# two gated cross-attention layers, each with a mixture-of-experts feed-forward stage

A Trainium2 kernel in Tile, and a series of changes to it. Each change is traced through the code, then its result is given.

The kernel handles two batches of 256 queries per group and overlaps the first attention of one group (`front`) with the remaining layers of the group before it (`back`). Both stages are Python generators that yield cost estimates, and `together` always advances the stage with the smaller share of its total, which fixes the code order. TensorE makes projections, scores and transposes into PSUM, ScalarE evacuates the transposes and the query and key projections and evaluates the activation functions, VectorE evacuates the scores and does reductions and residual updates, and GpSimd does normalising multiplies and bias adds. Pools share slots by tag: `sp` score tiles fill four PSUM banks, `mm` tiles fill the other four, and `aT`, `ex`, `xn` and `t4` tiles rotate in SBUF. Tile derives the waits for tile accesses and slot releases.

## The inputs

The reference program's inputs, by name, type and shape:

~~~text
x: float32 [64, 256, 256]
ctx_1024: float32 [64, 120, 256]
g_xattn: float32 [2]
g_ffn: float32 [2]
L0_xattn_Wq: float32 [1024, 256]
L0_xattn_Wk: float32 [1024, 256]
L0_xattn_Wv: float32 [1024, 256]
L0_xattn_Wo: float32 [256, 1024]
L0_xattn_bo: float32 [256]
L0_ffn_gate_w: float32 [256, 8]
L0_ffn_gate_b: float32 [8]
L0_ffn_expert_w: float32 [8, 256, 256]
L0_ffn_expert_b: float32 [8, 256]
L1_xattn_wq: float32 [256, 256]
L1_xattn_bq: float32 [256]
L1_xattn_wk: float32 [256, 256]
L1_xattn_bk: float32 [256]
L1_xattn_wv: float32 [256, 256]
L1_xattn_bv: float32 [256]
L1_xattn_wo: float32 [256, 256]
L1_xattn_bo: float32 [256]
L1_ffn_router_indices: int32 [512, 2]
L1_ffn_routing_weights: float32 [512, 8]
L1_ffn_gate_up_proj: float32 [8, 256, 512]
L1_ffn_gate_up_proj_bias: float32 [8, 512]
L1_ffn_down_proj: float32 [8, 256, 256]
L1_ffn_down_proj_bias: float32 [8, 256]
~~~

## The kernel

This version passes the check below.

~~~python
from contextlib import ExitStack
from itertools import product
import concourse.bass as bass
import concourse.tile as tile
from concourse import mybir
from concourse.masks import make_identity
from concourse._compat import with_exitstack
F32 = mybir.dt.float32
I32 = mybir.dt.int32
AF = mybir.ActivationFunctionType
ALU = mybir.AluOpType
AX = mybir.AxisListType
P = 128
D = 256
NQ = 256
NK = 120
NB = 2
NT = NB * NQ // P
TOK = NB * NQ
CTX = NB * NK
H0, D0 = 16, 64
H1, D1 = 16, 16
NC0 = H0 * D0 // P
NE = 8
VW = 2 * D1
EPS = 1e-5
THRESHOLD = 0.1
ALPHA = 1.702
LIMIT = 7.0
@with_exitstack
def kernel_body(
    ctx: ExitStack,
    tc: tile.TileContext,
    x,
    ctxT,
    g,
    wqT0,
    wkT0,
    wvT0,
    woT0,
    bo0,
    gate_w,
    gate_b,
    expert_w,
    expert_b,
    wq1,
    bq1,
    wk1,
    bk1,
    wv1,
    bv1,
    wo1,
    bo1,
    ridx,
    rw,
    gu_w,
    gu_b,
    dn_w,
    dn_b,
    out,
    n_groups,
):
    nc = tc.nc
    PSUM = bass.MemoryType.PSUM
    const = ctx.enter_context(tc.tile_pool(name="const", bufs=1))
    wp = ctx.enter_context(tc.tile_pool(name="weights", bufs=1))
    xp = ctx.enter_context(tc.tile_pool(name="x", bufs=3))
    cp = ctx.enter_context(tc.tile_pool(name="ctx", bufs=3))
    lnp = ctx.enter_context(tc.tile_pool(name="ln", bufs=2))
    xnp = ctx.enter_context(tc.tile_pool(name="xn", bufs=1))
    t4 = ctx.enter_context(tc.tile_pool(name="t4", bufs=4))
    qp = ctx.enter_context(tc.tile_pool(name="q", bufs=2))
    kp = ctx.enter_context(tc.tile_pool(name="k", bufs=2))
    vp = ctx.enter_context(tc.tile_pool(name="v", bufs=2))
    exp_f = ctx.enter_context(tc.tile_pool(name="exp_f", bufs=4))
    exp_b = ctx.enter_context(tc.tile_pool(name="exp_b", bufs=4))
    atp = ctx.enter_context(tc.tile_pool(name="attnT", bufs=8))
    aop = ctx.enter_context(tc.tile_pool(name="ao", bufs=1))
    bdp = ctx.enter_context(tc.tile_pool(name="bd", bufs=2))
    sm = ctx.enter_context(tc.tile_pool(name="small", bufs=4))
    ps_s = ctx.enter_context(tc.tile_pool(name="ps_s", bufs=2, space=PSUM))
    ps_m = ctx.enter_context(tc.tile_pool(name="ps_m", bufs=4, space=PSUM))
    def mm_psum():
        return ps_m.tile([P, 512], F32, tag="mm", name="mm")
    def t_psum():
        return ps_m.tile([P, 512], F32, tag="mm", name="tp")
    xv = x.rearrange("(b p c) d -> p b (c d)", p=P, c=NQ // P)
    ov = out.rearrange("(b p c) d -> p b (c d)", p=P, c=NQ // P)
    ctxv = ctxT.rearrange("(k p) n -> p k n", p=P)
    def load_group(gi):
        xt = xp.tile([P, NT, D], F32, tag="x", name="xt")
        nc.sync.dma_start(
            out=xt.rearrange("p (b c) d -> p b (c d)", b=NB),
            in_=xv[:, gi * NB : (gi + 1) * NB, :],
        )
        ct = cp.tile([P, 2, CTX], F32, tag="ct", name="ct")
        nc.sync.dma_start(out=ct, in_=ctxv[:, :, gi * CTX : (gi + 1) * CTX])
        return xt, ct
    first = load_group(0)
    def weight(ap, name, k):
        n = ap.shape[-1]
        t = wp.tile([P, k, n], F32, tag=name, name=name)
        nc.sync.dma_start(out=t, in_=ap.rearrange("(k p) n -> p k n", p=P))
        return t
    def rows(ap, name):
        n = ap.shape[-1]
        t = const.tile([P, n], F32, tag=name, name=name)
        nc.sync.dma_start(out=t, in_=ap.partition_broadcast(P))
        return t
    def plain(ap, name, dtype=F32):
        t = const.tile(list(ap.shape), dtype, tag=name, name=name)
        nc.sync.dma_start(out=t, in_=ap)
        return t
    ident = const.tile([P, P], F32, tag="ident", name="ident")
    make_identity(nc, ident)
    mhalf = const.tile([P, NT], F32, tag="mhalf", name="mhalf")
    nc.gpsimd.memset(mhalf, -0.5)
    wk0_s = weight(wkT0, "wk0", 2)
    wv0_s = weight(wvT0, "wv0", 2)
    wq0_s = weight(wqT0, "wq0", 2)
    g_s = rows(g, "g")
    bo0_s = rows(bo0, "bo0")
    wo0_s = weight(woT0, "wo0", NC0)
    gw_s = weight(gate_w, "gw", 2)
    gb_s = rows(gate_b, "gb")
    ew_s = wp.tile([P, 2, NE, D], F32, tag="ew", name="ew")
    for k in range(2):
        nc.sync.dma_start(
            out=ew_s[:, k], in_=expert_w[:, k * P : (k + 1) * P, :].rearrange("e p n -> p e n")
        )
    def padded(ap, name):
        t = const.tile([P, ap.shape[-1]], F32, tag=name, name=name)
        nc.gpsimd.memset(t, 0.0)
        nc.sync.dma_start(out=t[: ap.shape[0], :], in_=ap)
        return t
    eb_s = padded(expert_b, "eb")
    wT = const.tile([P, TOK], F32, tag="wT", name="wT")
    nc.gpsimd.memset(wT, 0.0)
    wq1_s = weight(wq1, "wq1", 2)
    wk1_s = weight(wk1, "wk1", 2)
    wv1_s = weight(wv1, "wv1", 2)
    wo1_s = weight(wo1, "wo1", 2)
    bq1_s = plain(bq1, "bq1")
    bk1_s = plain(bk1, "bk1")
    bv1_s = rows(bv1, "bv1")
    bo1_s = rows(bo1, "bo1")
    tg = const.tile([P, 4], F32, tag="tg", name="tg")
    nc.scalar.activation(tg, g_s, AF.Tanh)
    tg_x0, tg_x1, tg_f0, tg_f1 = (tg[:, i : i + 1] for i in range(4))
    nc.vector.tensor_scalar(bo0_s, bo0_s, tg_x0, None, ALU.mult)
    nc.vector.tensor_scalar(bo1_s, bo1_s, tg_x1, None, ALU.mult)
    hmask8 = const.tile([P, 8], F32, tag="hmask8", name="hmask8")
    nc.gpsimd.memset(hmask8, 1.0)
    nc.gpsimd.affine_select(
        out=hmask8, in_=hmask8, compare_op=ALU.is_ge, fill=0.0,
        base=0, pattern=[[-D1, 8]], channel_multiplier=1,
    )
    nc.gpsimd.affine_select(
        out=hmask8, in_=hmask8, compare_op=ALU.is_ge, fill=0.0,
        base=D1 - 1, pattern=[[D1, 8]], channel_multiplier=-1,
    )
    hmask = const.tile([P, 2], F32, tag="hmask", name="hmask")
    nc.gpsimd.tensor_tensor(hmask, hmask8[:, 0:2], hmask8[:, 2:4], ALU.add)
    nc.gpsimd.tensor_tensor(hmask, hmask, hmask8[:, 4:6], ALU.add)
    nc.gpsimd.tensor_tensor(hmask, hmask, hmask8[:, 6:8], ALU.add)
    vsp = []
    for i in range(2):
        t = const.tile([NK, NB, H1 // 2, 2 * VW], F32, tag=f"vsp{i}", name=f"vsp{i}")
        nc.gpsimd.memset(t, 0.0)
        vsp.append(t)
    def layernorm_T(xt):
        st = lnp.tile([P, NT, 6], F32, tag="st", name="st")
        mv = lnp.tile([P, NT, 2], F32, tag="mv", name="mv")
        for t in range(NT):
            nc.vector.bn_stats(out=st[:, t, :], in_=xt[:, t, :])
            nc.vector.bn_aggr(out=mv[:, t, :], in_=st[:, t, :])
        rstd = lnp.tile([P, NT], F32, tag="rstd", name="rstd")
        nc.gpsimd.tensor_scalar(rstd, mv[:, :, 1], EPS, None, ALU.add)
        nc.gpsimd.tensor_tensor(rstd, rstd, mhalf, ALU.pow)
        yield 0.5
        xn = xnp.tile([P, NT, D], F32, tag="xn", name="xn")
        for t in range(NT):
            nc.vector.tensor_scalar(
                xn[:, t, :], xt[:, t, :], mv[:, t, 0:1], rstd[:, t : t + 1],
                ALU.subtract, ALU.mult,
            )
        yield 0.5
        xnT = t4.tile([P, 2, TOK], F32, tag="t4", name="xnT")
        for k in range(2):
            tp = t_psum()
            for t in range(NT):
                nc.tensor.transpose(
                    tp[:, t * P : (t + 1) * P], xn[:, t, k * P : (k + 1) * P], ident
                )
            nc.scalar.copy(xnT[:, k, :], tp)
            yield 0.5
        return xnT
    def softmax(sp, scale, pool):
        sv = sp[:, :, : 4 * NK].rearrange("p j (c n) -> p j c n", n=NK)
        mx = sm.tile([P, 2, 4], F32, tag="mx", name="mx")
        nc.vector.tensor_reduce(mx, sv, AX.X, ALU.max)
        ex = pool.tile([P, 2, 4, NK], F32, tag="ex", name="ex")
        nc.vector.tensor_tensor(
            ex, sv, mx.unsqueeze(3).to_broadcast([P, 2, 4, NK]), ALU.subtract
        )
        nc.scalar.activation(ex, ex, AF.Exp, scale=scale)
        s = sm.tile([P, 2, 4], F32, tag="sum", name="sum")
        nc.vector.tensor_reduce(s, ex, AX.X, ALU.add)
        nc.vector.reciprocal(s, s)
        nc.gpsimd.tensor_tensor(
            ex, ex, s.unsqueeze(3).to_broadcast([P, 2, 4, NK]), ALU.mult
        )
        return ex
    def score_psum():
        return [ps_s.tile([P, 2, 512], F32, tag="sp", name="sp") for _ in range(2)]
    def transposed(blocks):
        tp = t_psum()
        for o, block in enumerate(blocks):
            nc.tensor.transpose(tp[:NK, o * P : (o + 1) * P], block, ident)
        aT = atp.tile([NK, 2, NQ], F32, tag="aT", name="aT")
        nc.scalar.copy(aT.rearrange("p j n -> p (j n)"), tp[:NK, :])
        return aT
    def project_out(xt, ts, aoT, w, n, gate):
        ps = mm_psum()
        for i in range(2):
            for c in range(n):
                nc.tensor.matmul(
                    ps[:, i * D : (i + 1) * D],
                    lhsT=aoT[:, c, i * P : (i + 1) * P],
                    rhs=w[:, c, :],
                    start=(c == 0),
                    stop=(c == n - 1),
                )
            if n > 2 and i == 0:
                yield 0.43 * n
        xs = xt[:, ts : ts + 2, :].rearrange("p t d -> p (t d)")
        nc.vector.scalar_tensor_tensor(xs, ps, gate, xs, ALU.mult, ALU.add)
        yield 0.43 * n
    def add_bias(xt, gated_bias):
        nc.gpsimd.tensor_tensor(
            xt, xt, gated_bias.unsqueeze(1).to_broadcast([P, NT, D]), ALU.add
        )
    def context0(ct):
        kT = kp.tile([P, NC0, CTX], F32, tag="kT", name="kT", bufs=1)
        for c2 in range(NC0 // 2):
            ps = mm_psum()
            for i in range(2):
                c = c2 * 2 + i
                for k in range(2):
                    nc.tensor.matmul(
                        ps[:, i * CTX : (i + 1) * CTX],
                        lhsT=wk0_s[:, k, c * P : (c + 1) * P],
                        rhs=ct[:, k, :],
                        start=(k == 0),
                        stop=(k == 1),
                    )
            nc.scalar.copy(
                kT[:, c2 * 2 : c2 * 2 + 2, :].rearrange("p c n -> p (c n)"), ps[:, : 2 * CTX]
            )
            yield 1.6
        vs = []
        for b in range(NB):
            v = vp.tile([NK, H0 * D0], F32, tag="v0", name="v0")
            for n in range(2):
                ps = mm_psum()
                for k in range(2):
                    nc.tensor.matmul(
                        ps[:NK, :],
                        lhsT=ct[:, k, b * NK : (b + 1) * NK],
                        rhs=wv0_s[:, k, n * 512 : (n + 1) * 512],
                        start=(k == 0),
                        stop=(k == 1),
                    )
                nc.scalar.copy(v[:, n * 512 : (n + 1) * 512], ps[:NK, :])
                yield 1.7
            vs.append(v)
        return kT, vs
    def attention0(xt, xnT, kT, vs):
        nch = NC0 // 2
        def queries(b, hf):
            qT = qp.tile([P, nch, NQ], F32, tag="qT", name="qT")
            for c2 in range(nch // 2):
                ps = mm_psum()
                for i in range(2):
                    c = hf * nch + c2 * 2 + i
                    for k in range(2):
                        nc.tensor.matmul(
                            ps[:, i * NQ : (i + 1) * NQ],
                            lhsT=wq0_s[:, k, c * P : (c + 1) * P],
                            rhs=xnT[:, k, b * NQ : (b + 1) * NQ],
                            start=(k == 0),
                            stop=(k == 1),
                        )
                nc.scalar.copy(
                    qT[:, c2 * 2 : c2 * 2 + 2, :].rearrange("p c n -> p (c n)"), ps
                )
                yield 1.7
            return qT
        def scores(b, hf, qT):
            sps = score_psum()
            for u in (1, 0):
                for i in range(2):
                    ci = u * 2 + i
                    for t, j in product(range(2), range(2)):
                        o = (t * 2 + i) * NK
                        r = slice(j * D0, (j + 1) * D0)
                        nc.tensor.matmul(
                            sps[u][:, j, o : o + NK],
                            lhsT=qT[r, ci, t * P : (t + 1) * P],
                            rhs=kT[r, hf * nch + ci, b * NK : (b + 1) * NK],
                            start=True,
                            stop=True,
                        )
            exs = {u: softmax(sps[u], D0**-0.5, exp_f) for u in (1, 0)}
            yield 1.8
            return exs
        def attend(b, hf, exs, aoT):
            aTs = {}
            for c in reversed(range(nch)):
                ex = exs[c // 2]
                aTs[c] = transposed(
                    [ex[:, j, t * 2 + c % 2, :] for j in range(2) for t in range(2)]
                )
                yield 0.45
            pss = [mm_psum() for _ in range(nch // 2)]
            for c in range(nch):
                for j in range(2):
                    h = 2 * (hf * nch + c) + j
                    nc.tensor.matmul(
                        pss[c // 2][j * D0 : (j + 1) * D0, c % 2 * NQ : (c % 2 + 1) * NQ],
                        lhsT=vs[b][:, h * D0 : (h + 1) * D0],
                        rhs=aTs[c][:, j, :],
                        start=True,
                        stop=True,
                    )
            for c2 in range(nch // 2):
                c = hf * nch + c2 * 2
                nc.scalar.copy(
                    aoT[:, c : c + 2, :], pss[c2].rearrange("p (i n) -> p i n", i=2)
                )
            yield 2.2
        def finish(b, hf, exs):
            yield from attend(b, hf, exs, aoT[b])
            if hf == 1:
                yield from project_out(xt, b * 2, aoT[b], wo0_s, NC0, tg_x0)
        add_bias(xt, bo0_s)
        aoT = {}
        before = None
        for b in range(NB):
            aoT[b] = aop.tile([P, NC0, NQ], F32, tag="ao0", name="ao0")
            for hf in range(2):
                qT = yield from queries(b, hf)
                exs = yield from scores(b, hf, qT)
                if before is not None:
                    yield from finish(*before)
                before = (b, hf, exs)
        yield from finish(*before)
    def add_weighted_bias(xt, w, bias):
        tp = t_psum()
        for t in range(NT):
            nc.tensor.transpose(tp[:NE, t * P : (t + 1) * P], w[:, t, :], ident)
        nc.scalar.copy(wT[:NE, :], tp[:NE, :])
        yield 0.5
        for tt in range(NT // 2):
            ps = mm_psum()
            for i in range(2):
                t = tt * 2 + i
                nc.tensor.matmul(
                    ps[:, i * D : (i + 1) * D],
                    lhsT=wT[:, t * P : (t + 1) * P],
                    rhs=bias,
                    start=True,
                    stop=True,
                )
            xs = xt[:, tt * 2 : tt * 2 + 2, :].rearrange("p t d -> p (t d)")
            nc.vector.tensor_tensor(xs, ps, xs, ALU.add)
            yield 0.9
    def ffn0(xt):
        xnT = yield from layernorm_T(xt)
        ps = mm_psum()
        for t in range(NT):
            for k in range(2):
                nc.tensor.matmul(
                    ps[:, t * NE : (t + 1) * NE],
                    lhsT=xnT[:, k, t * P : (t + 1) * P],
                    rhs=gw_s[:, k, :],
                    start=(k == 0),
                    stop=(k == 1),
                )
        full = [P, NT, NE]
        w = sm.tile(full, F32, tag="w", name="w")
        s = sm.tile([P, NT], F32, tag="ws", name="ws")
        z = sm.tile([P, NT], F32, tag="wz", name="wz")
        wide = s.unsqueeze(2).to_broadcast(full)
        nc.vector.tensor_tensor(
            w, ps[:, : NT * NE].rearrange("p (t e) -> p t e", t=NT),
            gb_s.unsqueeze(1).to_broadcast(full), ALU.add,
        )
        nc.vector.tensor_reduce(s, w, AX.X, ALU.max)
        nc.vector.tensor_tensor(w, w, wide, ALU.subtract)
        nc.scalar.activation(w, w, AF.Exp)
        yield 1.8
        nc.vector.tensor_reduce(s, w, AX.X, ALU.add)
        nc.vector.reciprocal(s, s)
        nc.vector.tensor_tensor(w, w, wide, ALU.mult)
        nc.vector.scalar_tensor_tensor(w, w, THRESHOLD, w, ALU.is_ge, ALU.mult)
        nc.vector.tensor_reduce(s, w, AX.X, ALU.add)
        nc.vector.tensor_scalar(z, s, 0.0, None, ALU.is_equal)
        nc.vector.tensor_tensor(s, s, z, ALU.add)
        nc.vector.reciprocal(s, s)
        nc.vector.tensor_tensor(w, w, wide, ALU.mult)
        nc.vector.tensor_scalar(w, w, tg_f0, None, ALU.mult)
        yield 1.0
        for t in range(NT):
            for e2 in range(NE // 2):
                ps = mm_psum()
                for k in range(2):
                    nc.tensor.matmul(
                        ps,
                        lhsT=xnT[:, k, t * P : (t + 1) * P],
                        rhs=ew_s[:, k, e2 * 2 : e2 * 2 + 2, :].rearrange("p e n -> p (e n)"),
                        start=(k == 0),
                        stop=(k == 1),
                    )
                for i in range(2):
                    e = e2 * 2 + i
                    nc.vector.scalar_tensor_tensor(
                        xt[:, t, :], ps[:, i * D : (i + 1) * D], w[:, t, e : e + 1],
                        xt[:, t, :], ALU.mult, ALU.add,
                    )
                yield 1.7
            if t == 0:
                yield from add_weighted_bias(xt, w, eb_s)
    def context1(ct, v):
        ps = mm_psum()
        for m in range(2):
            for k in range(2):
                nc.tensor.matmul(
                    ps[:, m * CTX : (m + 1) * CTX],
                    lhsT=wk1_s[:, k, m * P : (m + 1) * P],
                    rhs=ct[:, k, :],
                    start=(k == 0),
                    stop=(k == 1),
                )
        kT = kp.tile([P, 2, CTX], F32, tag="kT1", name="kT1", bufs=1)
        for m in range(2):
            nc.scalar.activation(
                kT[:, m, :], ps[:, m * CTX : (m + 1) * CTX], AF.Identity,
                bias=bk1_s[:, m : m + 1],
            )
        yield 1.6
        ps = mm_psum()
        for b in range(NB):
            for k in range(2):
                nc.tensor.matmul(
                    ps[:NK, b * D : (b + 1) * D],
                    lhsT=ct[:, k, b * NK : (b + 1) * NK],
                    rhs=wv1_s[:, k, :],
                    start=(k == 0),
                    stop=(k == 1),
                )
        pv = ps[:NK, :].rearrange("p (b r i d) -> p b r i d", b=NB, i=2, d=D1)
        bv = bv1_s[:NK, :].rearrange("p (r i d) -> p r i d", i=2, d=D1)
        for i in range(2):
            for b in range(NB):
                o = i * (VW + D1)
                nc.vector.tensor_tensor(
                    v[:, b, :, o : o + D1], pv[:, b, :, i, :], bv[:, :, i, :], ALU.add
                )
        yield 1.7
        return kT
    def attention1(xt, kT, v):
        xnT = yield from layernorm_T(xt)
        qT = t4.tile([P, 2, TOK], F32, tag="t4", name="qT1")
        for m in range(2):
            ps = mm_psum()
            for k in range(2):
                nc.tensor.matmul(
                    ps,
                    lhsT=wq1_s[:, k, m * P : (m + 1) * P],
                    rhs=xnT[:, k, :],
                    start=(k == 0),
                    stop=(k == 1),
                )
            nc.scalar.activation(qT[:, m, :], ps, AF.Identity, bias=bq1_s[:, m : m + 1])
            yield 1.7
        aoT = t4.tile([P, 2, TOK], F32, tag="t4", name="ao1")
        add_bias(xt, bo1_s)
        def scores(b, m):
            kbd = bdp.tile([P, 2, NK], F32, tag="kbd", name="kbd")
            nc.gpsimd.tensor_tensor(
                kbd,
                kT[:, m, b * NK : (b + 1) * NK].unsqueeze(1).to_broadcast([P, 2, NK]),
                hmask.unsqueeze(2).to_broadcast([P, 2, NK]),
                ALU.mult,
            )
            sps = score_psum()
            for t in range(2):
                o = b * NQ + t * P
                for r in range(4):
                    rows = slice(r * VW, (r + 1) * VW)
                    nc.tensor.matmul(
                        sps[r // 2][:, r % 2, t * 2 * NK : (t + 1) * 2 * NK],
                        lhsT=qT[rows, m, o : o + P],
                        rhs=kbd[rows].rearrange("p h n -> p (h n)"),
                        start=True,
                        stop=True,
                    )
            exs = [softmax(sp, D1**-0.5, exp_b) for sp in sps]
            yield 1.0
            return exs
        def attend(b, m, exs):
            aTs = []
            for r in range(4):
                ex = exs[r // 2]
                aTs.append(
                    transposed([ex[:, r % 2, t * 2 + i, :] for i in range(2) for t in range(2)])
                )
                yield 0.45
            ps = mm_psum()
            for i in range(2):
                for r in reversed(range(4)):
                    nc.tensor.matmul(
                        ps[r * VW : (r + 1) * VW, :NQ],
                        lhsT=v[:, b, m * 4 + r, i * VW : (i + 1) * VW],
                        rhs=aTs[r][:, i, :],
                        start=(i == 0),
                        stop=(i == 1),
                    )
            nc.scalar.copy(aoT[:, m, b * NQ : (b + 1) * NQ], ps[:, :NQ])
            yield 1.2
        def finish(b, m, exs):
            yield from attend(b, m, exs)
            if m == 1:
                yield from project_out(
                    xt, b * 2, aoT[:, :, b * NQ : (b + 1) * NQ], wo1_s, 2, tg_x1
                )
        before = None
        for b in range(NB):
            for m in range(2):
                exs = yield from scores(b, m)
                if before is not None:
                    yield from finish(*before)
                before = (b, m, exs)
        yield from finish(*before)
    def ffn1(xt):
        shape = [P, NT, NE]
        idx = sm.tile([P, NT, 2], I32, tag="idx", name="idx", bufs=1)
        rws = sm.tile(shape, F32, tag="rws", name="rws", bufs=1)
        for b in range(NB):
            tb = slice(b * NQ, (b + 1) * NQ)
            nc.sync.dma_start(
                out=idx[:, b * 2 : b * 2 + 2, :], in_=ridx[tb, :].rearrange("(p c) k -> p c k", p=P)
            )
            nc.sync.dma_start(
                out=rws[:, b * 2 : b * 2 + 2, :], in_=rw[tb, :].rearrange("(p c) e -> p c e", p=P)
            )
        gub_s = plain(gu_b, "gub")
        dnb_s = padded(dn_b, "dnb")
        lane_i = sm.tile([P, NE], I32, tag="lane_i", name="lane_i", bufs=1)
        nc.gpsimd.iota(lane_i, pattern=[[1, NE]], base=0, channel_multiplier=0)
        lane = sm.tile([P, NE], F32, tag="lane", name="lane", bufs=1)
        nc.vector.tensor_copy(lane, lane_i)
        idxf = sm.tile([P, NT, 2], F32, tag="idxf", name="idxf", bufs=1)
        nc.vector.tensor_copy(idxf, idx)
        w = sm.tile(shape, F32, tag="w1", name="w1", bufs=1)
        hit = sm.tile(shape, F32, tag="hit", name="hit", bufs=1)
        for k, o in enumerate((w, hit)):
            nc.vector.tensor_tensor(
                o, lane.unsqueeze(1).to_broadcast(shape),
                idxf[:, :, k : k + 1].to_broadcast(shape), ALU.is_equal,
            )
        nc.vector.tensor_tensor(w, w, hit, ALU.add)
        nc.vector.tensor_tensor(w, w, rws, ALU.mult)
        nc.vector.tensor_scalar(w, w, tg_f1, None, ALU.mult)
        xnT = yield from layernorm_T(xt)
        yield from add_weighted_bias(xt, w, dnb_s)
        for e in range(NE):
            gu = exp_b.tile([P, 2, 2, D], F32, tag="ex", name="gu")
            nc.sync.dma_start(out=gu, in_=gu_w[e].rearrange("(k p) s n -> p k s n", p=P))
            dn = cp.tile([P, 2, D], F32, tag="ct", name="dn")
            nc.sync.dma_start(out=dn, in_=dn_w[e].rearrange("(k p) n -> p k n", p=P))
            hT = t4.tile([P, 2, TOK], F32, tag="t4", name="hT")
            for m in range(2):
                pss = []
                for s in range(2):
                    ps = mm_psum()
                    for k in range(2):
                        nc.tensor.matmul(
                            ps,
                            lhsT=gu[:, k, s, m * P : (m + 1) * P],
                            rhs=xnT[:, k, :],
                            start=(k == 0),
                            stop=(k == 1),
                        )
                    pss.append(ps)
                gate = atp.tile([P, TOK], F32, tag="aT", name="gate")
                up = atp.tile([P, TOK], F32, tag="aT", name="up")
                sig = atp.tile([P, TOK], F32, tag="aT", name="sig")
                nc.vector.tensor_scalar(
                    gate, pss[0], gub_s[:, e, 0, m : m + 1], LIMIT, ALU.add, ALU.min
                )
                nc.vector.tensor_scalar(
                    up, pss[1], gub_s[:, e, 1, m : m + 1], LIMIT, ALU.add, ALU.min
                )
                nc.vector.tensor_scalar(up, up, -LIMIT, 1.0, ALU.max, ALU.add)
                nc.scalar.activation(sig, gate, AF.Sigmoid, scale=ALPHA)
                nc.vector.tensor_tensor(gate, gate, sig, ALU.mult)
                nc.vector.tensor_tensor(hT[:, m, :], up, gate, ALU.mult)
                yield 3.4
            for tt in range(NT // 2):
                ps = mm_psum()
                for i in range(2):
                    t = tt * 2 + i
                    for m in range(2):
                        nc.tensor.matmul(
                            ps[:, i * D : (i + 1) * D],
                            lhsT=hT[:, m, t * P : (t + 1) * P],
                            rhs=dn[:, m, :],
                            start=(m == 0),
                            stop=(m == 1),
                        )
                for i in range(2):
                    t = tt * 2 + i
                    nc.vector.scalar_tensor_tensor(
                        xt[:, t, :], ps[:, i * D : (i + 1) * D], w[:, t, e : e + 1],
                        xt[:, t, :], ALU.mult, ALU.add,
                    )
                yield 1.7
    def front(xt, ct):
        xnT = yield from layernorm_T(xt)
        kT, vs = yield from context0(ct)
        yield from attention0(xt, xnT, kT, vs)
    def back(gi, xt, ct):
        kT = yield from context1(ct, vsp[gi % 2])
        yield from ffn0(xt)
        yield from attention1(xt, kT, vsp[gi % 2])
        if gi == 0:
            yield from ffn1(xt)
        nc.sync.dma_start(
            out=ov[:, gi * NB : (gi + 1) * NB, :],
            in_=xt.rearrange("p (b c) d -> p b (c d)", b=NB),
        )
    def together(*stages):
        live = [[0.0, i, g, total] for i, (g, total) in enumerate(stages)]
        while live:
            s = min(live)
            try:
                s[0] += next(s[2]) / s[3]
            except StopIteration:
                live.remove(s)
    FRONT, BACK, FIRST = 66.0, 63.0, 105.0
    loaded = {0: first}
    for gi in range(n_groups + 1):
        stages = []
        if gi + 1 < n_groups:
            loaded[gi + 1] = load_group(gi + 1)
        if gi > 0:
            stages.append((back(gi - 1, *loaded.pop(gi - 1)), FIRST if gi == 1 else BACK))
        if gi < n_groups:
            stages.append((front(*loaded[gi]), FRONT))
        together(*stages)
def _laid_out(i):
    import numpy as np
    c = np.ascontiguousarray
    a = {k: np.asarray(v) for k, v in i.items()}
    def columns(v):
        return c(v.reshape(-1, P).T)
    gu = a["L1_ffn_gate_up_proj"]
    gub = a["L1_ffn_gate_up_proj_bias"]
    return {
        "x": c(a["x"].reshape(-1, D)),
        "ctxT": c(a["ctx_1024"].reshape(-1, D).T),
        "g": np.concatenate([a["g_xattn"], a["g_ffn"]]),
        "wqT0": c(a["L0_xattn_Wq"].T),
        "wkT0": c(a["L0_xattn_Wk"].T),
        "wvT0": c(a["L0_xattn_Wv"].T),
        "woT0": c(a["L0_xattn_Wo"].T),
        "bo0": c(a["L0_xattn_bo"]),
        "gate_w": c(a["L0_ffn_gate_w"]),
        "gate_b": c(a["L0_ffn_gate_b"]),
        "expert_w": c(a["L0_ffn_expert_w"]),
        "expert_b": c(a["L0_ffn_expert_b"]),
        "wq1": c(a["L1_xattn_wq"]),
        "bq1": columns(a["L1_xattn_bq"]),
        "wk1": c(a["L1_xattn_wk"]),
        "bk1": columns(a["L1_xattn_bk"]),
        "wv1": c(a["L1_xattn_wv"]),
        "bv1": c(a["L1_xattn_bv"]),
        "wo1": c(a["L1_xattn_wo"]),
        "bo1": c(a["L1_xattn_bo"]),
        "ridx": c(a["L1_ffn_router_indices"]),
        "rw": c(a["L1_ffn_routing_weights"]),
        "gu_w": c(gu.reshape(NE, D, D, 2).transpose(0, 1, 3, 2)),
        "gu_b": c(gub.reshape(NE, 2, P, 2).transpose(2, 0, 3, 1)),
        "dn_w": c(a["L1_ffn_down_proj"]),
        "dn_b": c(a["L1_ffn_down_proj_bias"]),
    }
def _program(arrays, n_tokens, n_groups):
    import concourse.bacc as bacc
    nc = bacc.Bacc("TRN2", target_bir_lowering=False, num_devices=1)
    args = [
        nc.dram_tensor(f"in_{k}", v.shape, mybir.dt.from_np(v.dtype), kind="ExternalInput").ap()
        for k, v in arrays.items()
    ]
    args.append(nc.dram_tensor("out_x", (n_tokens, D), F32, kind="ExternalOutput").ap())
    with tile.TileContext(nc) as tc:
        kernel_body(tc, *args, n_groups=n_groups)
    return nc
def kernel(**inputs):
    from concourse.bass_utils import run_bass_kernel_spmd
    arrays = _laid_out(inputs)
    n = arrays["x"].shape[0]
    nc = _program(arrays, n, n // TOK)
    r = run_bass_kernel_spmd(nc, [{f"in_{k}": v for k, v in arrays.items()}], core_ids=[0])
    return r.results[0]["out_x"].reshape(n // NQ, NQ, D)
~~~

## The check

Each version is built for the chip and then run in the instruction-level simulator with its race detector on. The run must end, and the outputs must be finite and agree with the reference within bounds. A version can fail by a data race (a PSUM bank conflict among them), a semaphore race, a deadlock, NaN or inf, wrong values, a read of memory that it has not written, or a refusal by the build. The simulator fills memory that was never written with NaN and refuses most reads of bytes that still belong to an earlier tile. Tile gives a tile its slot at its first write; tiles of one tag take their slots in the order in which the code first writes them, while other ready work may be reordered; a deadlock over slots is found when the kernel is built.

## Change 1, to the kernel above

This one passes the check and is taken as given; some later changes start from it.

~~~diff
--- before.py
+++ after.py
@@ -311,7 +311,7 @@
                             start=True,
                             stop=True,
                         )
-            exs = {u: softmax(sps[u], D0**-0.5, exp_f) for u in (1, 0)}
+            exs = {t: softmax(sps[t], D0**-0.5, exp_f) for t in (1, 0)}
             yield 1.8
             return exs
         def attend(b, hf, exs, aoT):
~~~

## Change 2, to the kernel above

~~~diff
--- before.py
+++ after.py
@@ -74,7 +74,7 @@
     vp = ctx.enter_context(tc.tile_pool(name="v", bufs=2))
     exp_f = ctx.enter_context(tc.tile_pool(name="exp_f", bufs=4))
     exp_b = ctx.enter_context(tc.tile_pool(name="exp_b", bufs=4))
-    atp = ctx.enter_context(tc.tile_pool(name="attnT", bufs=8))
+    atp = ctx.enter_context(tc.tile_pool(name="attnT", bufs=6))
     aop = ctx.enter_context(tc.tile_pool(name="ao", bufs=1))
     bdp = ctx.enter_context(tc.tile_pool(name="bd", bufs=2))
     sm = ctx.enter_context(tc.tile_pool(name="small", bufs=4))
~~~

The change lowers the slots of the `attnT` pool, which holds the `aT`, `gate`, `up` and `sig` tiles under one tag, from eight to six. Two things are to be checked: whether the `aT` tiles that both `attend` functions hold while `together` interleaves them can always get slots, and whether `gate`, `up` and `sig` in `ffn1` can get theirs beside the front stage's `aT` tiles.

In each `attend` the first matmul reads the `aT` written last, so four tiles stay held until the fourth exists. A circle needs all six slots held while neither function owns four. `together` advances the smaller cost share. Beside `FIRST`, front tiles of b = 0, hf = 1 start at 34.8, 35.25, 35.7 and 36.15 of 66, the fourth at 0.5477; back tiles of b = 1, m = 1 start at 0.5415, 0.5458, 0.5501 and 0.5544. Six slots hold four front and two back tiles. Two back `tp` tiles wait in PSUM, the other two `mm` slots take `pss`, and the front matmuls free slots. Beside `BACK` the fourth front tile (52.23/66 = 0.7914) likewise precedes the third back one (49.9/63 = 0.7921). Wherever else two such sets of four come close, one function's fourth tile is written before the other's first.

An `ffn1` step writes `gate`, `up` and `sig`, and its own VectorE multiplies read them last. Step e = 2, m = 1 starts at 88.82/105 = 0.8459, between the front's third tile (0.8452) and fourth (0.8520). Three plus three fill six, and those multiplies free slots for the fourth.

Verdict: it passes the check.

Result: the version passed the check.

## Change 3, on top of change 1

~~~diff
--- before.py
+++ after.py
@@ -1,5 +1,4 @@
 from contextlib import ExitStack
-from itertools import product
 import concourse.bass as bass
 import concourse.tile as tile
 from concourse import mybir
@@ -213,10 +212,12 @@
         return ex
     def score_psum():
         return [ps_s.tile([P, 2, 512], F32, tag="sp", name="sp") for _ in range(2)]
-    def transposed(blocks):
+    def transposed(exs, c):
         tp = t_psum()
-        for o, block in enumerate(blocks):
-            nc.tensor.transpose(tp[:NK, o * P : (o + 1) * P], block, ident)
+        for j in range(2):
+            for t in range(2):
+                o = (j * 2 + t) * P
+                nc.tensor.transpose(tp[:NK, o : o + P], exs[t][:, j, c, :], ident)
         aT = atp.tile([NK, 2, NQ], F32, tag="aT", name="aT")
         nc.scalar.copy(aT.rearrange("p j n -> p (j n)"), tp[:NK, :])
         return aT
@@ -298,14 +299,12 @@
             return qT
         def scores(b, hf, qT):
             sps = score_psum()
-            for u in (1, 0):
-                for i in range(2):
-                    ci = u * 2 + i
-                    for t, j in product(range(2), range(2)):
-                        o = (t * 2 + i) * NK
+            for t in (1, 0):
+                for ci in range(nch):
+                    for j in range(2):
                         r = slice(j * D0, (j + 1) * D0)
                         nc.tensor.matmul(
-                            sps[u][:, j, o : o + NK],
+                            sps[t][:, j, ci * NK : (ci + 1) * NK],
                             lhsT=qT[r, ci, t * P : (t + 1) * P],
                             rhs=kT[r, hf * nch + ci, b * NK : (b + 1) * NK],
                             start=True,
@@ -315,15 +314,12 @@
             yield 1.8
             return exs
         def attend(b, hf, exs, aoT):
-            aTs = {}
-            for c in reversed(range(nch)):
-                ex = exs[c // 2]
-                aTs[c] = transposed(
-                    [ex[:, j, t * 2 + c % 2, :] for j in range(2) for t in range(2)]
-                )
+            aTs = []
+            for c in range(nch):
+                aTs.append(transposed(exs, c))
                 yield 0.45
             pss = [mm_psum() for _ in range(nch // 2)]
-            for c in range(nch):
+            for c in reversed(range(nch)):
                 for j in range(2):
                     h = 2 * (hf * nch + c) + j
                     nc.tensor.matmul(
@@ -333,7 +329,7 @@
                         start=True,
                         stop=True,
                     )
-            for c2 in range(nch // 2):
+            for c2 in reversed(range(nch // 2)):
                 c = hf * nch + c2 * 2
                 nc.scalar.copy(
                     aoT[:, c : c + 2, :], pss[c2].rearrange("p (i n) -> p i n", i=2)
@@ -495,37 +491,37 @@
                 ALU.mult,
             )
             sps = score_psum()
-            for t in range(2):
-                o = b * NQ + t * P
-                for r in range(4):
-                    rows = slice(r * VW, (r + 1) * VW)
-                    nc.tensor.matmul(
-                        sps[r // 2][:, r % 2, t * 2 * NK : (t + 1) * 2 * NK],
-                        lhsT=qT[rows, m, o : o + P],
-                        rhs=kbd[rows].rearrange("p h n -> p (h n)"),
-                        start=True,
-                        stop=True,
-                    )
-            exs = [softmax(sp, D1**-0.5, exp_b) for sp in sps]
+            for half in range(2):
+                for t in (1, 0):
+                    for j in range(2):
+                        i = (half + t) % 2
+                        r = slice((j * 2 + i) * VW, (j * 2 + i + 1) * VW)
+                        o = b * NQ + t * P
+                        nc.tensor.matmul(
+                            sps[t][:, j, i * 2 * NK : (i + 1) * 2 * NK],
+                            lhsT=qT[r, m, o : o + P],
+                            rhs=kbd[r].rearrange("p h n -> p (h n)"),
+                            start=True,
+                            stop=True,
+                        )
+            exs = {t: softmax(sps[t], D1**-0.5, exp_b) for t in (1, 0)}
             yield 1.0
             return exs
         def attend(b, m, exs):
             aTs = []
-            for r in range(4):
-                ex = exs[r // 2]
-                aTs.append(
-                    transposed([ex[:, r % 2, t * 2 + i, :] for i in range(2) for t in range(2)])
-                )
+            for c in range(4):
+                aTs.append(transposed(exs, c))
                 yield 0.45
             ps = mm_psum()
-            for i in range(2):
-                for r in reversed(range(4)):
+            for c in (3, 1, 2, 0):
+                for j in range(2):
+                    r, i = j * 2 + c // 2, c % 2
                     nc.tensor.matmul(
                         ps[r * VW : (r + 1) * VW, :NQ],
                         lhsT=v[:, b, m * 4 + r, i * VW : (i + 1) * VW],
-                        rhs=aTs[r][:, i, :],
-                        start=(i == 0),
-                        stop=(i == 1),
+                        rhs=aTs[c][:, j, :],
+                        start=(i == 1),
+                        stop=(i == 0),
                     )
             nc.scalar.copy(aoT[:, m, b * NQ : (b + 1) * NQ], ps[:, :NQ])
             yield 1.2
~~~

The change groups score tiles by query tile `t` in both attentions, makes `transposed` pick blocks from `exs` by `c`, and reorders the matmuls that follow. Two things are to be checked: whether block `c` of `exs[t]` in `attention1` holds the head that `attend` pairs with `v`, and whether matmuls from different row strips of `qT` never write one bank of `sps[t]` at the same time.

In `attention1` a matmul writes strip r = 2j + i of `qT` against both key blocks of `kbd`, so block h lands at column (2i + h) · 120 of `sps[t][:, j, ...]`. Block c of `exs[t]` is strip 2j + c // 2, head c % 2, and `attend` uses `r, i = j * 2 + c // 2, c % 2`. The pairing with `v` holds.

A slice `sps[t][:, j, :]` is 512 fp32, one 2 KiB bank. At half = 0, t = 1, j = 0, i is 1: partitions 32 to 63 of `qT` go into columns 240 to 479. Four matmuls later, at half = 1, t = 1, j = 0, i is 0: partitions 0 to 31 go into columns 0 to 239 of that bank, on the same 128 output partitions. With K = 32 these are different row tiles, which the Trainium skill (TensorE: Matmul & The Clock Gate) describes as running concurrently. Both sit on PE with disjoint columns and ready operands, so only queue order stands between them. The skill's PSUM page leaves synchronising row tiles on one bank to software, so the two writes race.

Verdict: it fails with a data race.

Result: the version failed with a data race.

~~~text
PsumBankConflict: PSUM bank conflict (core 0): PE WRITE(sp_1068) and the earlier PE WRITE(sp_1068) both use PSUM bank 0, partitions 0-31, and nothing orders them: the earlier instruction is PE instruction #429 and engine PE is only synchronized with PE instructions through #414. PSUM collision: two Tensor Engine matmuls from different row tiles (stationary operands at SBUF partitions 32 and 0, tiling mode 32x128) write the same PSUM bank quadrant (partitions 0-127 and 0-127) without ordering. The PE array runs different row tiles of one tiling mode concurrently; on trn2 this is NRT error 1004 (PSUM_COLLISION) at 4 or more fp32 columns per matmul and silently wrong sums at 1-2 columns. Order the two with a semaphore wait, or put them on different banks. (neuron-cc's scheduler fences such pairs, in a pass concourse does not run; Tile serializes the accesses to each PSUM bank.)
[cut]
~~~

## Change 4, to the kernel above

~~~diff
--- before.py
+++ after.py
@@ -23,6 +23,7 @@
 NC0 = H0 * D0 // P
 NE = 8
 VW = 2 * D1
+EW = 32
 EPS = 1e-5
 THRESHOLD = 0.1
 ALPHA = 1.702
@@ -64,11 +65,11 @@
     PSUM = bass.MemoryType.PSUM
     const = ctx.enter_context(tc.tile_pool(name="const", bufs=1))
     wp = ctx.enter_context(tc.tile_pool(name="weights", bufs=1))
-    xp = ctx.enter_context(tc.tile_pool(name="x", bufs=3))
-    cp = ctx.enter_context(tc.tile_pool(name="ctx", bufs=3))
+    xp = ctx.enter_context(tc.tile_pool(name="x", bufs=4))
+    cp = ctx.enter_context(tc.tile_pool(name="ctx", bufs=4))
     lnp = ctx.enter_context(tc.tile_pool(name="ln", bufs=2))
-    xnp = ctx.enter_context(tc.tile_pool(name="xn", bufs=1))
-    t4 = ctx.enter_context(tc.tile_pool(name="t4", bufs=4))
+    xnp = ctx.enter_context(tc.tile_pool(name="xn", bufs=3))
+    t4 = ctx.enter_context(tc.tile_pool(name="t4", bufs=5))
     qp = ctx.enter_context(tc.tile_pool(name="q", bufs=2))
     kp = ctx.enter_context(tc.tile_pool(name="k", bufs=2))
     vp = ctx.enter_context(tc.tile_pool(name="v", bufs=2))
~~~

The change adds a constant `EW` and raises the slots of the `x` and `ctx` pools to four, of `xn` to three and of `t4` to five. Two things are to be checked: whether the tiles of `x`, `ct`, `xn` and `t4` still take and release slots in an order that cannot deadlock, and whether all SBUF pools together fit in the usable bytes of a partition.

At most three `x` tiles are live, for groups gi − 1, gi and gi + 1, against four slots. The `ct` tiles follow the same groups, and `dn` joins after `context1` has read the oldest. Each stage holds one `xn` at a time, two against three slots. In the `t4` tag the front's `xnT` meets at most two tiles that the back needs at once, such as `qT1` and `ao1`, three against five. Slot order holds.

The Trainium skill (SBUF — State Buffer) leaves about 208 KiB, 212,992 bytes, of a partition usable. In pool order, unpadded, the bytes are: `const` 16,136 (two `vsp` tiles are 8,192 of it); `weights` 57,408; `x` 4 × 4,096; `ctx` 4 × 2,048; `ln` 288; `xn` 3 × 4,096; `t4` 5 × 4,096; `q` 8,192; `k` 9,600; `v` 8,192; `exp_f` 4 × 3,840; `exp_b` 4 × 4,096; `attnT` 8 × 2,048. That sums to 205,288 and leaves at most 7,704. The next pool, `ao`, holds one [128, 8, 256] fp32 tile, 8,192 bytes per partition. It has no room, so the build stops there.

Verdict: the build refuses it.

Result: the version was refused by the build.

~~~text
ValueError: Not enough space for pool "ao" with 8 kb per partition, max_allocated=0 in MemoryType.SB. There was 7.21875 kb per partition left
  Pool allocated at kernel.py:79
  line 715, in kernel: nc = _program(arrays, n, n // TOK)
  line 709, in _program: kernel_body(tc, *args, n_groups=n_groups)
~~~

## Change 5, on top of change 1

~~~diff
--- before.py
+++ after.py
@@ -1,5 +1,4 @@
 from contextlib import ExitStack
-from itertools import product
 import concourse.bass as bass
 import concourse.tile as tile
 from concourse import mybir
@@ -213,10 +212,12 @@
         return ex
     def score_psum():
         return [ps_s.tile([P, 2, 512], F32, tag="sp", name="sp") for _ in range(2)]
-    def transposed(blocks):
+    def transposed(exs, c):
         tp = t_psum()
-        for o, block in enumerate(blocks):
-            nc.tensor.transpose(tp[:NK, o * P : (o + 1) * P], block, ident)
+        for j in range(2):
+            for t in range(2):
+                o = (j * 2 + t) * P
+                nc.tensor.transpose(tp[:NK, o : o + P], exs[t][:, j, c, :], ident)
         aT = atp.tile([NK, 2, NQ], F32, tag="aT", name="aT")
         nc.scalar.copy(aT.rearrange("p j n -> p (j n)"), tp[:NK, :])
         return aT
@@ -298,14 +299,12 @@
             return qT
         def scores(b, hf, qT):
             sps = score_psum()
-            for u in (1, 0):
-                for i in range(2):
-                    ci = u * 2 + i
-                    for t, j in product(range(2), range(2)):
-                        o = (t * 2 + i) * NK
+            for t in (1, 0):
+                for ci in range(nch):
+                    for j in range(2):
                         r = slice(j * D0, (j + 1) * D0)
                         nc.tensor.matmul(
-                            sps[u][:, j, o : o + NK],
+                            sps[t][:, j, ci * NK : (ci + 1) * NK],
                             lhsT=qT[r, ci, t * P : (t + 1) * P],
                             rhs=kT[r, hf * nch + ci, b * NK : (b + 1) * NK],
                             start=True,
@@ -315,15 +314,12 @@
             yield 1.8
             return exs
         def attend(b, hf, exs, aoT):
-            aTs = {}
-            for c in reversed(range(nch)):
-                ex = exs[c // 2]
-                aTs[c] = transposed(
-                    [ex[:, j, t * 2 + c % 2, :] for j in range(2) for t in range(2)]
-                )
+            aTs = []
+            for c in range(nch):
+                aTs.append(transposed(exs, c))
                 yield 0.45
             pss = [mm_psum() for _ in range(nch // 2)]
-            for c in range(nch):
+            for c in reversed(range(nch)):
                 for j in range(2):
                     h = 2 * (hf * nch + c) + j
                     nc.tensor.matmul(
@@ -333,7 +329,7 @@
                         start=True,
                         stop=True,
                     )
-            for c2 in range(nch // 2):
+            for c2 in reversed(range(nch // 2)):
                 c = hf * nch + c2 * 2
                 nc.scalar.copy(
                     aoT[:, c : c + 2, :], pss[c2].rearrange("p (i n) -> p i n", i=2)
@@ -511,21 +507,19 @@
             return exs
         def attend(b, m, exs):
             aTs = []
-            for r in range(4):
-                ex = exs[r // 2]
-                aTs.append(
-                    transposed([ex[:, r % 2, t * 2 + i, :] for i in range(2) for t in range(2)])
-                )
+            for c in range(4):
+                aTs.append(transposed(exs, c))
                 yield 0.45
             ps = mm_psum()
-            for i in range(2):
-                for r in reversed(range(4)):
+            for c in (3, 1, 2, 0):
+                for j in range(2):
+                    r, i = j * 2 + c // 2, c % 2
                     nc.tensor.matmul(
                         ps[r * VW : (r + 1) * VW, :NQ],
                         lhsT=v[:, b, m * 4 + r, i * VW : (i + 1) * VW],
-                        rhs=aTs[r][:, i, :],
-                        start=(i == 0),
-                        stop=(i == 1),
+                        rhs=aTs[c][:, j, :],
+                        start=(i == 1),
+                        stop=(i == 0),
                     )
             nc.scalar.copy(aoT[:, m, b * NQ : (b + 1) * NQ], ps[:, :NQ])
             yield 1.2
~~~

The change groups the score tiles of `attention0` by query tile, makes `transposed` pick blocks from `exs` by `t`, `j` and `c`, and rewrites both `attend` functions around it. Two things are to be checked: whether each strip of `ps` in `attention1` gets its `start=True` matmul first, and whether `exs[t][:, j, c, :]` there holds the query tile and head that `attend` assumes.

The order `for c in (3, 1, 2, 0)` visits strips r = 1 and 3 at c = 3, then 0 and 2 at c = 1, all with i = 1 and `start=(i == 1)` true. c = 2 and c = 0 then add i = 0 to the same strips. Each strip of `ps` is 32 partitions, its own quadrant, so a start clears only its own strip's bits. This place holds.

The `scores` of `attention1` still writes `sps[r // 2][:, r % 2, t * 2 * NK : (t + 1) * 2 * NK]`. After `softmax`, the block at first index a, second index j, block c is therefore strip 2a + j, query tile c // 2, head c % 2. `transposed(exs, c)` reads `exs[t][:, j, c, :]` and files it under query tile t, while `attend` multiplies it by `v` of strip 2j + c // 2. The two meanings agree only where t = j = c // 2, four of the sixteen blocks. For t = 0, j = 1, c = 0 the block holds strip 1, yet it is multiplied by the values of strip 2. Twelve blocks are mixed up, and `aoT` carries them through `project_out` into `xt` and the output.

Verdict: it gives wrong values.

Result: the version gave wrong values.

~~~text
output 0 (64, 256, 256): relative error 3.109e-01 (under 2e-2 is asked for); farthest at (1, 45, 3): -97.21409606933594 for 30.18060874938965
~~~
